# A change to a kernel

A Trainium2 kernel in Tile for eight cores. Each change is traced through the code before it is run; then its result is given, and at the end why.

## The inputs

From the reference program:

~~~python
kernel_name = 'mk_conv_preact_d2_conv_nchw64_r2_238195'
~~~

The reference program's inputs, by name, type and shape, before any split over the cores:

~~~text
x: bfloat16 [4, 32, 128, 128]
L0_conv_W_in: bfloat16 [255, 32]
L0_conv_W_dw: bfloat16 [85, 1, 3, 3]
L0_conv_fft_weight: bfloat16 [85, 1, 1, 8, 5]
L0_conv_W_out: bfloat16 [32, 85]
L1_conv_W_in: bfloat16 [255, 32]
L1_conv_W_dw: bfloat16 [85, 1, 3, 3]
L1_conv_fft_weight: bfloat16 [85, 1, 1, 8, 5]
L1_conv_W_out: bfloat16 [32, 85]
~~~

## The kernel

This version passes the check below.

~~~python
import numpy as np
import ml_dtypes
import concourse.bass as bass
import concourse.tile as tile
from contextlib import ExitStack
from concourse import mybir
from concourse.libnrt import get_dma_mask_from_physical, logical_to_physical_core_id, PhysicalAddress
BF = mybir.dt.bfloat16
F32 = mybir.dt.float32
U32 = mybir.dt.uint32
AF = mybir.ActivationFunctionType
ALU = mybir.AluOpType
HID, DIM = 85, 32
GN_EPS = 1e-5
def input_shard_spec():
    return {"x": (("core_a", "core_b"), None, "hbm", None)}
def _dft():
    rows, widx = [], []
    hh, ww = np.meshgrid(np.arange(8), np.arange(8), indexing="ij")
    for v in range(5):
        for u in range(8):
            if v in (0, 4):
                if u > 4:
                    continue
                ids = [(u, v)] if u in (0, 4) else [(u, v), (8 - u, v)]
            else:
                ids = [(u, v)]
            ph = 2 * np.pi * (u * hh + v * ww) / 8
            c, s = np.cos(ph), np.sin(ph)
            for b in ((c,) if (v in (0, 4) and u in (0, 4)) else (c, s)):
                rows.append((b / np.linalg.norm(b)).reshape(64))
                widx.append(ids)
    F = np.array(rows)
    assert F.shape == (64, 64) and np.allclose(F @ F.T, np.eye(64))
    S = np.zeros((40, 64))
    for f, ids in enumerate(widx):
        for (u, v) in ids:
            S[u * 5 + v, f] += 1.0 / len(ids)
    return F, S
def _consts():
    F, S = _dft()
    A = np.zeros((8, 2, 8, 2, 64))
    for p in range(2):
        A[:, p, :, p, :] = F.reshape(64, 8, 8).transpose(1, 2, 0)
    A = A.reshape(128, 128)
    cb = np.zeros((128, 512))
    cb[:, 0:128] = np.eye(128)
    cb[:, 128:256] = A
    cb[:, 256:384] = A.T
    cb[0:40, 384:448] = S
    cb[0:40, 448:512] = S
    k = np.arange(128)
    cf = (k[:, None] % 32 == k[None, :] % 32).astype(np.float32) / 16384.0
    return cb.astype(ml_dtypes.bfloat16), cf
def _peer(arm, r):
    me = arm.logical
    phys = logical_to_physical_core_id(me - me % 8 + r, arm.node_id_4)
    pa = PhysicalAddress.from_phys(phys, node_id=arm.node_id_4)
    return dict(pid=pa.pnc, routing_id=pa.rid, dma_engine_mask=get_dma_mask_from_physical(arm.pa.phys, phys))
def _engines(mask):
    return bin(mask).count("1")
def kernel(tc, ins, outs):
    nc = tc.nc
    cb_np, cf_np = _consts()
    cb_d = nc.inline_tensor(cb_np, name="cb")
    cf_d = nc.inline_tensor(cf_np, name="cf")
    x, out = ins["x"], outs[0]
    ET = mybir.EngineType
    GROUPS = [list(range(8))]
    with ExitStack() as es:
        pool = es.enter_context(tc.sbuf_pool(name="c", bufs=1))
        work = es.enter_context(tc.sbuf_pool(name="w", bufs=4))
        psA = es.enter_context(tc.psum_pool(name="pa", bufs=4))
        psB = es.enter_context(tc.psum_pool(name="pb", bufs=4))
        dram = es.enter_context(tc.tile_pool(name="d", bufs=1, space=bass.MemoryType.DRAM))
        es.enter_context(tc.manual_schedule(engines={ET.PE, ET.Activation, ET.DVE}))
        XB0 = pool.tile([128, 2, 1024], BF, name="XB0")
        XP = [pool.tile([128, 18, 130], BF, name=f"XP{l}") for l in range(2)]
        XS = [pool.tile([128, 2, 2, 512], BF, name=f"XS{l}") for l in range(2)]
        XH = [pool.tile([128, 2, 2, 4, 128], BF, name=f"XH{l}") for l in range(2)]
        HX = [pool.tile([128, 128], BF, name=f"HX{l}") for l in range(2)]
        st = [pool.tile([128, 2, n], F32, name=f"st{n}") for n in (2, 4)]
        sx = [pool.tile([128, 2, n], F32, name=f"sx{n}") for n in (2, 4)]
        X2 = pool.tile([128, 4, 512], BF, name="X2")
        obuf = [dram.tile([4, DIM, 2, 4, 512], BF, name=f"obuf{q}") for q in range(4)]
        cb = pool.tile([128, 512], BF, name="cbs")
        comb = pool.tile([128, 128], F32, name="cfs")
        msk = pool.tile([128, 2], F32, name="msks")
        mhalf = pool.tile([128, 1], F32, name="mhalf")
        for kr in range(2):
            nc.sync.dma_start(out=XB0[:, kr, :], in_=x[0, :, :, :].rearrange("c (j k r) w -> k j c (r w)", j=4, k=2)[kr])
        nc.scalar.dma_start(out=cb[:], in_=cb_d[:])
        def load(l, q):
            W_in, W_dw, W_ff, W_out = (ins[f"L{l}_conv_{n}"] for n in ("W_in", "W_dw", "fft_weight", "W_out"))
            win = pool.tile([HID, 3, DIM], BF, name=f"win{l}")
            q.dma_start(out=win[:], in_=W_in[:, :].rearrange("(t o) c -> o t c", t=3))
            wdw = pool.tile([HID, 9], BF, name=f"wdw{l}")
            q.dma_start(out=wdw[:], in_=W_dw[:, :, :, :].rearrange("o u a b -> o (u a b)"))
            wff = pool.tile([HID, 40], BF, name=f"wff{l}")
            q.dma_start(out=wff[:], in_=W_ff[:, :, :, :, :].rearrange("o u t a b -> o (u t a b)"))
            wou = pool.tile([DIM, HID], BF, name=f"wou{l}")
            q.dma_start(out=wou[:], in_=W_out[:, :])
            return win, wdw, wff, wou
        raw0 = load(0, nc.scalar)
        nc.sync.dma_start(out=comb[:], in_=cf_d[:])
        rows_j = x[0, :, :, :].rearrange("c (j r) w -> r j c w", j=4)
        nc.sync.dma_start(out=XP[0][32:128, 0, 1:129], in_=rows_j[15, 0:3])
        nc.sync.dma_start(out=XP[0][0:96, 17, 1:129], in_=rows_j[0, 1:4])
        raw1 = load(1, nc.sync)
        for l in range(2):
            nc.gpsimd.memset(HX[l][:].bitcast(U32), 0)
        nc.gpsimd.memset(mhalf[:], -0.5)
        I, A, AT, E = cb[:, 0:128], cb[:, 128:256], cb[:, 256:384], cb[0:40, 384:512]
        def bank(p=None):
            return psB.tile([128, 512], F32, name="b")
        def expand(l, raw):
            win, wdw, _, _ = raw
            rep = pool.tile([HID, 3, 4, DIM], BF, name=f"rep{l}")
            nc.gpsimd.tensor_copy(out=rep[:], in_=win[:].unsqueeze(2).broadcast_to([HID, 3, 4, DIM]))
            dia = pool.tile([HID, 9, HID], BF, name=f"dia{l}")
            nc.gpsimd.tensor_tensor(out=dia[:], in0=I[0:HID, 0:HID].unsqueeze(1).broadcast_to([HID, 9, HID]),
                                    in1=wdw[:].unsqueeze(2).broadcast_to([HID, 9, HID]), op=ALU.mult)
            return rep, dia
        def weights(l, raw, exp):
            _, _, wff, wou = raw
            rep, dia = exp
            lt = [rep[:, t].rearrange("o g c -> o (g c)") for t in range(3)]
            r = {}
            pt = bank()
            for t in range(2):
                nc.tensor.matmul(pt[:, HID * t:HID * t + HID], lt[1 + t], I[0:HID, 0:HID], start=True, stop=True)
            nc.tensor.matmul(pt[0:HID, 200:200 + DIM], wou[:], I[0:DIM, 0:DIM], start=True, stop=True)
            nc.tensor.matmul(pt[0:40, 240:240 + HID], wff[:], I[0:HID, 0:HID], start=True, stop=True)
            r["wfg"] = pool.tile([128, 2, HID], F32, name=f"wfg{l}")
            nc.scalar.activation(out=r["wfg"][:], in_=pt[:, 0:2 * HID].rearrange("p (t o) -> p t o", t=2), func=AF.Copy)
            wft = pool.tile([40, HID], BF, name=f"wft{l}")
            nc.vector.tensor_copy(out=wft[:], in_=pt[0:40, 240:240 + HID])
            r["wo"] = pool.tile([HID, DIM], BF, name=f"wo{l}")
            nc.vector.tensor_copy(out=r["wo"][:], in_=pt[0:HID, 200:200 + DIM])
            r["wc"] = pool.tile([128, 9, HID], F32, name=f"wc{l}")
            for t0, n in ((0, 6), (6, 3)):
                pt = bank()
                nc.tensor.matmul(pt[:, 0:n * HID], lt[0], dia[:, t0:t0 + n].rearrange("o t k -> o (t k)"), start=True, stop=True)
                nc.scalar.activation(out=r["wc"][:, t0:t0 + n], in_=pt[:, 0:n * HID].rearrange("p (t o) -> p t o", o=HID), func=AF.Copy)
            pt = bank()
            nc.tensor.matmul(pt[:, 0:HID], E, wft[:], start=True, stop=True)
            r["wr"] = pool.tile([128, HID], F32, name=f"wr{l}")
            nc.vector.tensor_copy(out=r["wr"][:], in_=pt[:, 0:HID])
            r["dc"] = pool.tile([HID, 1], F32, name=f"dc{l}")
            nc.vector.tensor_copy(out=r["dc"][:], in_=wff[:, 0:1])
            return r
        def exchange(l, edges):
            n = 2 + 2 * l
            with tc.collective(replica_groups=GROUPS, shared_outs=[sx[l][:], HX[l][:]], sems=2, stream=f"pair{l}") as cc:
                for arm in tc.SwitchCoreId([ET.Pool]):
                    rank = arm.logical % 8
                    t = _peer(arm, rank ^ 1)
                    e = _engines(t["dma_engine_mask"])
                    if l == 0:
                        nc.gpsimd.memset(msk[:, 0:1], float(rank % 2))
                        nc.gpsimd.memset(msk[:, 1:2], float(1 - rank % 2))
                    for src, dst in edges(rank % 2):
                        cc.remote_dma(dst, src, remote_sem=cc.sems[0], **t)
                    cc.remote_dma(sx[l][:], st[l][:], remote_sem=cc.sems[1], **t)
                    cc.wait_inc(cc.sems[1], e, acquire=[sx[l][:]])
                    cc.wait_inc(cc.sems[0], len(edges(rank % 2)) * e, acquire=[HX[l][:]])
        def affine(l, w):
            n = 2 + 2 * l
            ps = bank()
            nc.tensor.matmul(ps[:, 0:2 * n], comb[:], st[l][:].rearrange("p a n -> p (a n)"), start=True, stop=False)
            nc.tensor.matmul(ps[:, 0:2 * n], comb[:], sx[l][:].rearrange("p a n -> p (a n)"), start=False, stop=True)
            m = pool.tile([128, 2], F32, name=f"mm{l}")
            nc.vector.tensor_reduce(out=m[:], in_=ps[:, 0:2 * n].rearrange("p (a n) -> p a n", a=2), axis=mybir.AxisListType.X, op=ALU.add)
            v = pool.tile([128, 2], F32, name=f"vv{l}")
            nc.vector.scalar_tensor_tensor(out=v[:, 0:1], in0=m[:, 0:1], scalar=m[:, 0:1], in1=m[:, 1:2], op0=ALU.mult, op1=ALU.subtract, reverse1=True)
            nc.vector.tensor_scalar(out=v[:, 1:2], in0=v[:, 0:1], scalar1=0.0, scalar2=GN_EPS, op0=ALU.max, op1=ALU.add)
            s = pool.tile([128, 1], F32, name=f"sc{l}")
            nc.gpsimd.tensor_tensor(out=s[:], in0=v[:, 1:2], in1=mhalf[:], op=ALU.pow)
            mhl = pool.tile([128, 2], BF, name=f"mhl{l}")
            nc.vector.tensor_scalar(out=mhl[:, 0:1], in0=m[:, 0:1], scalar1=-1.0, scalar2=None, op0=ALU.mult)
            nc.vector.scalar_tensor_tensor(out=mhl[:, 1:2], in0=m[:, 0:1], scalar=-1.0, in1=mhl[:, 0:1], op0=ALU.mult, op1=ALU.subtract)
            wg = pool.tile([128, HID], BF, name=f"wge{l}")
            nc.scalar.activation(out=wg[:], in_=w["wfg"][:, 1], func=AF.Copy, scale=s[:])
            wf = pool.tile([128, HID], BF, name=f"wfe{l}")
            nc.vector.tensor_scalar(out=wf[:], in0=w["wfg"][:, 0], scalar1=s[:], scalar2=None, op0=ALU.mult)
            wc = pool.tile([128, 9, HID], BF, name=f"wce{l}")
            nc.scalar.activation(out=wc[:, 0:4], in_=w["wc"][:, 0:4], func=AF.Copy, scale=s[:])
            nc.vector.tensor_scalar(out=wc[:, 4:9], in0=w["wc"][:, 4:9], scalar1=s[:], scalar2=None, op0=ALU.mult)
            mp = pool.tile([128, 2], F32, name=f"mp{l}")
            nc.gpsimd.tensor_tensor(out=mp[:], in0=m[:, 0:1].broadcast_to([128, 2]), in1=msk[:], op=ALU.mult)
            for i, p0, row in ((0, 0, 0), (1, 96, 17)):
                nc.gpsimd.tensor_scalar(out=XP[l][p0:p0 + 32, row, 1:129], in0=HX[l][p0:p0 + 32, :],
                                        scalar1=msk[p0:p0 + 32, i:i + 1], scalar2=mp[p0:p0 + 32, 1 - i:2 - i], op0=ALU.mult, op1=ALU.add)
            nc.gpsimd.tensor_copy(out=XP[l][:, :, 0:130:129], in_=m[:, 0:1].unsqueeze(1).broadcast_to([128, 18, 2]))
            return dict(w, wfe=wf, wge=wg, wce=wc, mhl=mhl, m=m)
        def gate_bias(l, w):
            pb = psA.tile([128, 512], F32, name="cv")
            for i in range(2):
                nc.tensor.matmul(pb[0:HID, 0:1], w["wge"][0:32, :], w["mhl"][0:32, i:i + 1], start=(i == 0), stop=(i == 1), tile_position=(0, 0))
            w["bg"] = pool.tile([HID, 1], F32, name=f"bg{l}")
            nc.vector.tensor_copy(out=w["bg"][:], in_=pb[0:HID, 0:1])
        def conv_bias(l, w):
            pb = psA.tile([128, 512], F32, name="cv")
            for i in range(2):
                nc.tensor.matmul(pb[0:HID, 0:1], w["wfe"][0:32, :], w["mhl"][0:32, i:i + 1], start=(i == 0), stop=(i == 1), tile_position=(0, 0))
            for t in range(9):
                for i in range(2):
                    nc.tensor.matmul(pb[0:HID, 1:2], w["wce"][0:32, t, :], w["mhl"][0:32, i:i + 1],
                                     start=(t == 0 and i == 0), stop=(t == 8 and i == 1), tile_position=(0, 0))
            w["bc"] = pool.tile([HID, 1], F32, name=f"bc{l}")
            pc = pool.tile([HID, 2], F32, name=f"pc{l}")
            nc.vector.tensor_copy(out=pc[:], in_=pb[0:HID, 0:2])
            nc.vector.scalar_tensor_tensor(out=w["bc"][:], in0=pc[:, 0:1], scalar=w["dc"][:], in1=pc[:, 1:2], op0=ALU.mult, op1=ALU.add)
        def transform(l, kr, hh):
            p0 = bank()
            for s in range(4):
                nc.tensor.matmul(p0[:, 128 * s:128 * s + 128], XS[l][:, kr, hh, 128 * s:128 * s + 128], I, start=True, stop=True)
            xt = work.tile([128, 4, 128], BF, name="xt")
            nc.scalar.activation(out=xt[:].rearrange("p s n -> p (s n)"), in_=p0[:], func=AF.Copy)
            p1 = bank()
            for s in range(4):
                nc.tensor.matmul(p1[:, 128 * s:128 * s + 128], xt[:, s, :], A, start=True, stop=True)
            nc.scalar.activation(out=XH[l][:, kr, hh].rearrange("p s n -> p (s n)"), in_=p1[:], func=AF.Copy)
        def mix(l, w, kr, hh):
            pts = [bank() for _ in range(4)]
            for s in range(4):
                for j in range(4):
                    nc.tensor.matmul(pts[j][:, HID * s:HID * s + HID], XH[l][32 * j:32 * j + 32, kr, hh, s, :], w["wfe"][32 * j:32 * j + 32, :],
                                     start=True, stop=True, tile_position=(32 * j, 0))
            v2 = work.tile([128, 4, 4, HID], BF, name="v2")
            for j in range(4):
                nc.vector.tensor_tensor(out=v2[:, j], in0=pts[j][:, 0:4 * HID].rearrange("p (s o) -> p s o", s=4),
                                        in1=w["wr"][:].unsqueeze(1).broadcast_to([128, 4, HID]), op=ALU.mult)
            return v2
        def gate(l, w, g, ge, pair):
            a, b = g
            pts = {j: bank() for j in pair}
            for j in pair:
                P = slice(32 * j, 32 * j + 32)
                rhs = XS[0][P, a, b, :] if l == 0 else XP[1][P, 1 + 8 * a + 4 * b:5 + 8 * a + 4 * b, 1:129]
                o = pts[j][0:HID, :] if l == 0 else pts[j][0:HID, :].rearrange("p (r w) -> p r w", w=128)
                nc.tensor.matmul(o, w["wge"][P, :], rhs, start=True, stop=True, tile_position=(32 * j, 0))
            for j in pair:
                nc.scalar.activation(out=ge[:, j, :], in_=pts[j][0:HID, :], func=AF.Gelu, bias=w["bg"][:])
        def conv(l, w, g, cvs, taps):
            a, b = g
            for t in taps:
                dy, dx = t // 3, t % 3
                for j in range(4):
                    P = slice(32 * j, 32 * j + 32)
                    if l == 0:
                        rhs = XP[0][P, 8 * a + dy:8 * a + dy + 8, 64 * b + dx:64 * b + dx + 64].rearrange("p r (s w) -> p s r w", w=16)
                        o = cvs[j][0:HID, :].rearrange("p (s r w) -> p s r w", s=4, w=16)
                    else:
                        rhs = XP[1][P, 8 * a + 4 * b + dy:8 * a + 4 * b + dy + 4, dx:dx + 128]
                        o = cvs[j][0:HID, :].rearrange("p (r w) -> p r w", w=128)
                    nc.tensor.matmul(o, w["wce"][P, t, :], rhs, start=(t == 0), stop=False, tile_position=(32 * j, 0))
        def inverse(l, w, g, cvs, v2s, ge):
            a, b = g
            fu = work.tile([HID, 4, 512], BF, name="fu")
            for j in range(4):
                if l == 0:
                    for s in range(4):
                        nc.tensor.matmul(cvs[j][0:HID, 128 * s:128 * s + 128], v2s[0][:, j, s, :], AT, start=False, stop=(s == 3))
                else:
                    o = cvs[j][0:HID, :].rearrange("p (r s w) -> p s r w", s=8, w=16)
                    for s in range(8):
                        nc.tensor.matmul(o[:, s], v2s[s // 4][:, j, s % 4, :], AT[:, 64 * b:64 * b + 64], start=False, stop=(s == 7))
                if j % 2 == 0:
                    nc.vector.scalar_tensor_tensor(out=fu[:, j, :], in0=cvs[j][0:HID, :], scalar=w["bc"][:], in1=ge[:, j, :], op0=ALU.add, op1=ALU.mult)
                else:
                    tm = work.tile([HID, 512], BF, name="tm")
                    nc.scalar.activation(out=tm[:], in_=cvs[j][0:HID, :], func=AF.Identity, bias=w["bc"][:])
                    nc.vector.tensor_tensor(out=fu[:, j, :], in0=tm[:], in1=ge[:, j, :], op=ALU.mult)
            return fu
        def wout(l, w, q, g, fu):
            a, b = g
            po = bank()
            for j in range(4):
                nc.tensor.matmul(po[32 * j:32 * j + 32, :], w["wo"][:], fu[:, j, :], start=True, stop=True, tile_position=(0, 32 * j))
            if l == 0:
                nc.vector.scalar_tensor_tensor(out=XS[1][:, a, b, :], in0=po[:], scalar=1.0, in1=XS[0][:, a, b, :], op0=ALU.mult, op1=ALU.add,
                                               accum_out=st[1][:, 0, q:q + 1])
                jk = work.tile([128, 512], BF, name="jk")
                nc.scalar.activation(out=jk[:], in_=XS[1][:, a, b, :], func=AF.Square, accum_out=st[1][:, 1, q:q + 1])
                strips = XS[1][:, a, b, :].rearrange("p (s r w) -> p r s w", s=4, w=16)
                nc.gpsimd.tensor_copy(out=XP[1][:, 1 + 8 * a:9 + 8 * a, 1 + 64 * b:65 + 64 * b].rearrange("p r (s w) -> p r s w", w=16), in_=strips)
                if a == 0:
                    nc.sync.dma_start(out=XP[1][0:96, 17, 1 + 64 * b:65 + 64 * b], in_=strips[32:128, 0])
                else:
                    nc.sync.dma_start(out=XP[1][32:128, 0, 1 + 64 * b:65 + 64 * b], in_=strips[0:96, 7])
            else:
                nc.vector.tensor_tensor(out=X2[:, q, :].rearrange("p (r w) -> p r w", w=128), in0=po[:].rearrange("p (r w) -> p r w", w=128),
                                        in1=XP[1][:, 1 + 8 * a + 4 * b:5 + 8 * a + 4 * b, 1:129], op=ALU.add)
                nc.sync.dma_start(out=out[0, :, 0:64, :].rearrange("c (j q r) w -> q j c (r w)", j=4, q=4)[q], in_=X2[:, q, :])
        G = ((0, 0), (0, 1), (1, 0), (1, 1))
        def layer(l, w, fill, tail):
            new = lambda n: work.tile([HID, 4, 512], BF, name=n)
            ge = new("ge")
            gate(l, w, G[0], ge, (0, 1))
            gate_bias_done = None
            v2 = {}
            v2[0] = mix(l, w, *G[0])
            gate(l, w, G[0], ge, (2, 3))
            if l == 1:
                v2[1] = mix(l, w, *G[1])
            conv_bias(l, w)
            prev = None
            for q, g in enumerate(G):
                nxt = q + 1 < 4
                k = q + 1 + l
                if k < 4:
                    v2[k] = mix(l, w, *G[k])
                cvs = [psA.tile([128, 512], F32, name="cv") for _ in range(4)]
                conv(l, w, g, cvs, range(0, 4))
                if nxt:
                    gn = new("ge")
                    gate(l, w, G[q + 1], gn, (0, 1))
                conv(l, w, g, cvs, range(4, 7))
                if nxt:
                    gate(l, w, G[q + 1], gn, (2, 3))
                conv(l, w, g, cvs, range(7, 9))
                fu = inverse(l, w, g, cvs, [v2[q]] if l == 0 else [v2[2 * g[0]], v2[2 * g[0] + 1]], ge)
                if prev is not None:
                    wout(l, w, q - 1, G[q - 1], prev)
                for f in fill[q]:
                    f()
                prev = fu
                if nxt:
                    ge = gn
            wout(l, w, 3, G[3], prev)
            for f in tail:
                f()
        exp0 = expand(0, raw0)
        for kr in range(2):
            jk = work.tile([128, 1024], BF, name="jq")
            nc.scalar.activation(out=jk[:], in_=XB0[:, kr, :], func=AF.Square, accum_out=st[0][:, 1, kr:kr + 1])
            nc.vector.tensor_copy(out=XS[0][:, kr].rearrange("p h (s r w) -> p r (h s) w", s=4, w=16),
                                  in_=XB0[:, kr, :].rearrange("p (r s w) -> p r s w", s=8, w=16))
            jk = work.tile([128, 1024], BF, name="jr")
            nc.vector.tensor_scalar(out=jk[:], in0=XB0[:, kr, :], scalar1=1.0, scalar2=0.0, op0=ALU.mult, op1=ALU.add, accum_out=st[0][:, 0, kr:kr + 1])
            nc.gpsimd.tensor_copy(out=XP[0][:, 1 + 8 * kr:9 + 8 * kr, 1:129], in_=XB0[:, kr, :].rearrange("p (r w) -> p r w", w=128))
        exchange(0, lambda odd: [(XB0[0:32, 0, 0:128], HX[0][96:128, :])] if odd else [(XB0[96:128, 1, 896:1024], HX[0][0:32, :])])
        w0 = weights(0, raw0, exp0)
        transform(0, 0, 0)
        transform(0, 0, 1)
        w0 = affine(0, w0)
        exp1 = expand(1, raw1)
        gate_bias(0, w0)
        box = {}
        def prep1():
            box["w"] = weights(1, raw1, exp1)
        T = lambda l, g: (lambda: transform(l, *g))
        layer(0, w0, [[T(0, G[2])], [T(0, G[3])], [prep1, T(1, G[0])], [T(1, G[1])]], [])
        def edges1(odd):
            return [(XP[1][0:32, 1, 1:129], HX[1][96:128, :])] if odd else [(XP[1][96:128, 16, 1:129], HX[1][0:32, :])]
        exchange(1, edges1)
        transform(1, *G[2])
        w1 = affine(1, box["w"])
        gate_bias(1, w1)
        transform(1, *G[3])
        layer(1, w1, [[]] * 4, [])
        with tc.collective(replica_groups=GROUPS, shared_outs=[o[:] for o in obuf], sems=4, stream="gather") as cc:
            for arm in tc.SwitchCoreId([ET.Pool]):
                rank = arm.logical % 8
                if rank:
                    t = _peer(arm, 0)
                    for q in range(4):
                        cc.remote_dma(obuf[q][rank // 2, :, rank % 2].rearrange("c j n -> j c n"), X2[:, q, :], remote_sem=cc.sems[q], **t)
                else:
                    cc.wait_entry_barrier(synchronizes=[o[:] for o in obuf])
                    tot = 0
                    for r in range(1, 8):
                        src = logical_to_physical_core_id(arm.logical + r, arm.node_id_4)
                        tot += _engines(get_dma_mask_from_physical(src, arm.pa.phys))
                    for q in range(4):
                        cc.wait_inc(cc.sems[q], tot, acquire=[obuf[q][:]])
                        dst = out[:, :, :, :].rearrange("b c (f j q r) w -> q (b c) (f j) (r w)", f=2, j=4, q=4)[q]
                        src = obuf[q][:].rearrange("b c f j n -> (b c) (f j) n")
                        nc.gpsimd.dma_start(out=dst[32:128], in_=src[32:128])
                        nc.gpsimd.dma_start(out=dst[0:32, 4:8], in_=src[0:32, 4:8])
~~~

## The check

Each version is built for the chip and then run in the instruction-level simulator with its race detector on. The run must end, and the outputs must be finite and agree with the reference within bounds. A version can fail by a data race, a semaphore race, a deadlock, NaN or inf, wrong values, a read of memory that it has not written, or a refusal by the build. The simulator fills memory that was never written with NaN and refuses most reads of bytes that still belong to an earlier tile. Tile gives a tile its slot at its first write; tiles of one tag take their slots in the order in which the code first writes them, while other ready work may be reordered; a deadlock over slots is found when the kernel is built. The race detector takes semaphore waits and drains, with what follows from them, as order. Queue order serves between TensorE's matmuls and transposes, except in the row-tile case below; on another engine it does not order a compute instruction's write after an earlier compute instruction's read, whatever the distance. It also counts as data races, when nothing orders them, two engines on one PSUM bank and 32-partition quadrant, reads included; two matmuls from different row tiles of one tiling mode into one bank and quadrant; and two Pool instructions in which different Q7 cores both read or both write the same 16 partitions, the cores being counted from each operand's start partition. A wait on an engine's compute instruction covers its earlier compute instructions. Most reads of SBUF or PSUM bytes last written under another tensor's name are refused, padding included.

## Change 1, to the kernel above

~~~diff
--- before.py
+++ after.py
@@ -73,7 +73,7 @@
         psA = es.enter_context(tc.psum_pool(name="pa", bufs=4))
         psB = es.enter_context(tc.psum_pool(name="pb", bufs=4))
         dram = es.enter_context(tc.tile_pool(name="d", bufs=1, space=bass.MemoryType.DRAM))
-        es.enter_context(tc.manual_schedule(engines={ET.PE, ET.Activation, ET.DVE}))
+        es.enter_context(tc.manual_schedule(engines={ET.PE, ET.Activation, ET.DVE, ET.Pool}))
         XB0 = pool.tile([128, 2, 1024], BF, name="XB0")
         XP = [pool.tile([128, 18, 130], BF, name=f"XP{l}") for l in range(2)]
         XS = [pool.tile([128, 2, 2, 512], BF, name=f"XS{l}") for l in range(2)]
@@ -102,6 +102,9 @@
             q.dma_start(out=wou[:], in_=W_out[:, :])
             return win, wdw, wff, wou
         raw0 = load(0, nc.scalar)
+        one = pool.tile([128, 1], F32, name="one")
+        nc.vector.memset(one[:], 0.0)
+        nc.scalar.activation(out=one[:], in_=one[:], func=AF.Gelu)
         nc.sync.dma_start(out=comb[:], in_=cf_d[:])
         rows_j = x[0, :, :, :].rearrange("c (j r) w -> r j c w", j=4)
         nc.sync.dma_start(out=XP[0][32:128, 0, 1:129], in_=rows_j[15, 0:3])
@@ -111,8 +114,8 @@
             nc.gpsimd.memset(HX[l][:].bitcast(U32), 0)
         nc.gpsimd.memset(mhalf[:], -0.5)
         I, A, AT, E = cb[:, 0:128], cb[:, 128:256], cb[:, 256:384], cb[0:40, 384:512]
-        def bank(p=None):
-            return psB.tile([128, 512], F32, name="b")
+        def bank(a=False):
+            return psA.tile([128, 512], F32, name="cv") if a else psB.tile([128, 512], F32, name="b")
         def expand(l, raw):
             win, wdw, _, _ = raw
             rep = pool.tile([HID, 3, 4, DIM], BF, name=f"rep{l}")
@@ -121,34 +124,40 @@
             nc.gpsimd.tensor_tensor(out=dia[:], in0=I[0:HID, 0:HID].unsqueeze(1).broadcast_to([HID, 9, HID]),
                                     in1=wdw[:].unsqueeze(2).broadcast_to([HID, 9, HID]), op=ALU.mult)
             return rep, dia
-        def weights(l, raw, exp):
+        def weights_a(l, raw, exp):
             _, _, wff, wou = raw
             rep, dia = exp
             lt = [rep[:, t].rearrange("o g c -> o (g c)") for t in range(3)]
             r = {}
-            pt = bank()
+            pt = bank(l == 0)
             for t in range(2):
                 nc.tensor.matmul(pt[:, HID * t:HID * t + HID], lt[1 + t], I[0:HID, 0:HID], start=True, stop=True)
             nc.tensor.matmul(pt[0:HID, 200:200 + DIM], wou[:], I[0:DIM, 0:DIM], start=True, stop=True)
             nc.tensor.matmul(pt[0:40, 240:240 + HID], wff[:], I[0:HID, 0:HID], start=True, stop=True)
-            r["wfg"] = pool.tile([128, 2, HID], F32, name=f"wfg{l}")
-            nc.scalar.activation(out=r["wfg"][:], in_=pt[:, 0:2 * HID].rearrange("p (t o) -> p t o", t=2), func=AF.Copy)
             wft = pool.tile([40, HID], BF, name=f"wft{l}")
             nc.vector.tensor_copy(out=wft[:], in_=pt[0:40, 240:240 + HID])
             r["wo"] = pool.tile([HID, DIM], BF, name=f"wo{l}")
             nc.vector.tensor_copy(out=r["wo"][:], in_=pt[0:HID, 200:200 + DIM])
-            r["wc"] = pool.tile([128, 9, HID], F32, name=f"wc{l}")
-            for t0, n in ((0, 6), (6, 3)):
-                pt = bank()
-                nc.tensor.matmul(pt[:, 0:n * HID], lt[0], dia[:, t0:t0 + n].rearrange("o t k -> o (t k)"), start=True, stop=True)
-                nc.scalar.activation(out=r["wc"][:, t0:t0 + n], in_=pt[:, 0:n * HID].rearrange("p (t o) -> p t o", o=HID), func=AF.Copy)
-            pt = bank()
+            r["wfg"] = pool.tile([128, 2, HID], F32, name=f"wfg{l}")
+            nc.scalar.activation(out=r["wfg"][:], in_=pt[:, 0:2 * HID].rearrange("p (t o) -> p t o", t=2), func=AF.Copy)
+            pt = bank(l == 0)
             nc.tensor.matmul(pt[:, 0:HID], E, wft[:], start=True, stop=True)
             r["wr"] = pool.tile([128, HID], F32, name=f"wr{l}")
             nc.vector.tensor_copy(out=r["wr"][:], in_=pt[:, 0:HID])
             r["dc"] = pool.tile([HID, 1], F32, name=f"dc{l}")
             nc.vector.tensor_copy(out=r["dc"][:], in_=wff[:, 0:1])
             return r
+        def weights_b(l, exp, r):
+            rep, dia = exp
+            r["wc"] = pool.tile([128, 9, HID], F32, name=f"wc{l}")
+            for t0, n in ((0, 6), (6, 3)):
+                pt = bank(l == 0)
+                nc.tensor.matmul(pt[:, 0:n * HID], rep[:, 0].rearrange("o g c -> o (g c)"), dia[:, t0:t0 + n].rearrange("o t k -> o (t k)"),
+                                 start=True, stop=True)
+                if t0 == 0:
+                    nc.scalar.activation(out=r["wc"][:, t0:t0 + n], in_=pt[:, 0:n * HID].rearrange("p (t o) -> p t o", o=HID), func=AF.Copy)
+                else:
+                    nc.vector.tensor_copy(out=r["wc"][:, t0:t0 + n], in_=pt[:, 0:n * HID].rearrange("p (t o) -> p t o", o=HID))
         def exchange(l, edges):
             n = 2 + 2 * l
             with tc.collective(replica_groups=GROUPS, shared_outs=[sx[l][:], HX[l][:]], sems=2, stream=f"pair{l}") as cc:
@@ -164,10 +173,13 @@
                     cc.remote_dma(sx[l][:], st[l][:], remote_sem=cc.sems[1], **t)
                     cc.wait_inc(cc.sems[1], e, acquire=[sx[l][:]])
                     cc.wait_inc(cc.sems[0], len(edges(rank % 2)) * e, acquire=[HX[l][:]])
-        def affine(l, w):
+        def own_stats(l):
             n = 2 + 2 * l
             ps = bank()
             nc.tensor.matmul(ps[:, 0:2 * n], comb[:], st[l][:].rearrange("p a n -> p (a n)"), start=True, stop=False)
+            return ps
+        def affine(l, w, ps):
+            n = 2 + 2 * l
             nc.tensor.matmul(ps[:, 0:2 * n], comb[:], sx[l][:].rearrange("p a n -> p (a n)"), start=False, stop=True)
             m = pool.tile([128, 2], F32, name=f"mm{l}")
             nc.vector.tensor_reduce(out=m[:], in_=ps[:, 0:2 * n].rearrange("p (a n) -> p a n", a=2), axis=mybir.AxisListType.X, op=ALU.add)
@@ -194,44 +206,50 @@
             nc.gpsimd.tensor_copy(out=XP[l][:, :, 0:130:129], in_=m[:, 0:1].unsqueeze(1).broadcast_to([128, 18, 2]))
             return dict(w, wfe=wf, wge=wg, wce=wc, mhl=mhl, m=m)
         def gate_bias(l, w):
-            pb = psA.tile([128, 512], F32, name="cv")
+            pb = bank()
             for i in range(2):
                 nc.tensor.matmul(pb[0:HID, 0:1], w["wge"][0:32, :], w["mhl"][0:32, i:i + 1], start=(i == 0), stop=(i == 1), tile_position=(0, 0))
             w["bg"] = pool.tile([HID, 1], F32, name=f"bg{l}")
             nc.vector.tensor_copy(out=w["bg"][:], in_=pb[0:HID, 0:1])
         def conv_bias(l, w):
-            pb = psA.tile([128, 512], F32, name="cv")
-            for i in range(2):
-                nc.tensor.matmul(pb[0:HID, 0:1], w["wfe"][0:32, :], w["mhl"][0:32, i:i + 1], start=(i == 0), stop=(i == 1), tile_position=(0, 0))
+            pb = bank()
+            nc.tensor.matmul(pb[0:HID, 0:2], w["wfe"][0:32, :], w["mhl"][0:32, :], start=True, stop=True, tile_position=(0, 0))
             for t in range(9):
-                for i in range(2):
-                    nc.tensor.matmul(pb[0:HID, 1:2], w["wce"][0:32, t, :], w["mhl"][0:32, i:i + 1],
-                                     start=(t == 0 and i == 0), stop=(t == 8 and i == 1), tile_position=(0, 0))
+                nc.tensor.matmul(pb[0:HID, 2:4], w["wce"][0:32, t, :], w["mhl"][0:32, :], start=(t == 0), stop=(t == 8), tile_position=(0, 0))
+            pc = pool.tile([HID, 2], F32, name=f"pc{l}")
+            nc.vector.tensor_reduce(out=pc[:], in_=pb[0:HID, 0:4].rearrange("p (a b) -> p a b", b=2), axis=mybir.AxisListType.X, op=ALU.add)
             w["bc"] = pool.tile([HID, 1], F32, name=f"bc{l}")
-            pc = pool.tile([HID, 2], F32, name=f"pc{l}")
-            nc.vector.tensor_copy(out=pc[:], in_=pb[0:HID, 0:2])
             nc.vector.scalar_tensor_tensor(out=w["bc"][:], in0=pc[:, 0:1], scalar=w["dc"][:], in1=pc[:, 1:2], op0=ALU.mult, op1=ALU.add)
-        def transform(l, kr, hh):
-            p0 = bank()
+        def evac(o, i, dve):
+            if dve:
+                nc.vector.tensor_copy(out=o, in_=i)
+            else:
+                nc.scalar.activation(out=o, in_=i, func=AF.Copy)
+        xts = {}
+        def trans_a(l, g, dve=False, a=False):
+            kr, hh = g
+            p0 = bank(a)
             for s in range(4):
                 nc.tensor.matmul(p0[:, 128 * s:128 * s + 128], XS[l][:, kr, hh, 128 * s:128 * s + 128], I, start=True, stop=True)
-            xt = work.tile([128, 4, 128], BF, name="xt")
-            nc.scalar.activation(out=xt[:].rearrange("p s n -> p (s n)"), in_=p0[:], func=AF.Copy)
-            p1 = bank()
+            xt = xts[l, g] = work.tile([128, 4, 128], BF, name="xt")
+            evac(xt[:].rearrange("p s n -> p (s n)"), p0[:], dve)
+        def trans_b(l, g, dve=False, a=False):
+            kr, hh = g
+            xt = xts[l, g]
+            p1 = bank(a)
             for s in range(4):
                 nc.tensor.matmul(p1[:, 128 * s:128 * s + 128], xt[:, s, :], A, start=True, stop=True)
-            nc.scalar.activation(out=XH[l][:, kr, hh].rearrange("p s n -> p (s n)"), in_=p1[:], func=AF.Copy)
-        def mix(l, w, kr, hh):
-            pts = [bank() for _ in range(4)]
+            evac(XH[l][:, kr, hh].rearrange("p s n -> p (s n)"), p1[:], dve)
+        def mix(l, w, g, v2, pair):
+            kr, hh = g
+            pts = {j: bank() for j in pair}
             for s in range(4):
-                for j in range(4):
+                for j in pair:
                     nc.tensor.matmul(pts[j][:, HID * s:HID * s + HID], XH[l][32 * j:32 * j + 32, kr, hh, s, :], w["wfe"][32 * j:32 * j + 32, :],
                                      start=True, stop=True, tile_position=(32 * j, 0))
-            v2 = work.tile([128, 4, 4, HID], BF, name="v2")
-            for j in range(4):
+            for j in pair:
                 nc.vector.tensor_tensor(out=v2[:, j], in0=pts[j][:, 0:4 * HID].rearrange("p (s o) -> p s o", s=4),
                                         in1=w["wr"][:].unsqueeze(1).broadcast_to([128, 4, HID]), op=ALU.mult)
-            return v2
         def gate(l, w, g, ge, pair):
             a, b = g
             pts = {j: bank() for j in pair}
@@ -266,7 +284,7 @@
                     o = cvs[j][0:HID, :].rearrange("p (r s w) -> p s r w", s=8, w=16)
                     for s in range(8):
                         nc.tensor.matmul(o[:, s], v2s[s // 4][:, j, s % 4, :], AT[:, 64 * b:64 * b + 64], start=False, stop=(s == 7))
-                if j % 2 == 0:
+                if j not in ((1,) if l == 0 else (1, 3)):
                     nc.vector.scalar_tensor_tensor(out=fu[:, j, :], in0=cvs[j][0:HID, :], scalar=w["bc"][:], in1=ge[:, j, :], op0=ALU.add, op1=ALU.mult)
                 else:
                     tm = work.tile([HID, 512], BF, name="tm")
@@ -292,45 +310,36 @@
             else:
                 nc.vector.tensor_tensor(out=X2[:, q, :].rearrange("p (r w) -> p r w", w=128), in0=po[:].rearrange("p (r w) -> p r w", w=128),
                                         in1=XP[1][:, 1 + 8 * a + 4 * b:5 + 8 * a + 4 * b, 1:129], op=ALU.add)
-                nc.sync.dma_start(out=out[0, :, 0:64, :].rearrange("c (j q r) w -> q j c (r w)", j=4, q=4)[q], in_=X2[:, q, :])
         G = ((0, 0), (0, 1), (1, 0), (1, 1))
-        def layer(l, w, fill, tail):
-            new = lambda n: work.tile([HID, 4, 512], BF, name=n)
-            ge = new("ge")
-            gate(l, w, G[0], ge, (0, 1))
-            gate_bias_done = None
-            v2 = {}
-            v2[0] = mix(l, w, *G[0])
-            gate(l, w, G[0], ge, (2, 3))
-            if l == 1:
-                v2[1] = mix(l, w, *G[1])
-            conv_bias(l, w)
+        def layer(l, w, before, after):
+            new = lambda: work.tile([HID, 4, 512], BF, name="ge")
+            ge = [new() for _ in range(1)]
+            v2 = [work.tile([128, 4, 4, HID], BF, name="v2")]
+            gate(l, w, G[0], ge[0], (0, 1))
+            mix(l, w, G[0], v2[0], (0, 1))
+            jobs = [lambda: gate(l, w, G[0], ge[0], (2, 3)), lambda: mix(l, w, G[0], v2[0], (2, 3)), lambda: conv_bias(l, w)]
             prev = None
             for q, g in enumerate(G):
-                nxt = q + 1 < 4
-                k = q + 1 + l
-                if k < 4:
-                    v2[k] = mix(l, w, *G[k])
+                if q + 1 < 4:
+                    ge.append(new())
+                    v2.append(work.tile([128, 4, 4, HID], BF, name="v2"))
+                    for p in ((0, 1), (2, 3)):
+                        jobs += [lambda p=p: gate(l, w, G[q + 1], ge[q + 1], p), lambda p=p: mix(l, w, G[q + 1], v2[q + 1], p)]
                 cvs = [psA.tile([128, 512], F32, name="cv") for _ in range(4)]
-                conv(l, w, g, cvs, range(0, 4))
-                if nxt:
-                    gn = new("ge")
-                    gate(l, w, G[q + 1], gn, (0, 1))
-                conv(l, w, g, cvs, range(4, 7))
-                if nxt:
-                    gate(l, w, G[q + 1], gn, (2, 3))
-                conv(l, w, g, cvs, range(7, 9))
-                fu = inverse(l, w, g, cvs, [v2[q]] if l == 0 else [v2[2 * g[0]], v2[2 * g[0] + 1]], ge)
+                n = len(jobs)
+                for t in range(9):
+                    while jobs and (n - len(jobs)) * 8 <= t * n:
+                        jobs.pop(0)()
+                    conv(l, w, g, cvs, [t])
+                for f in before[q]:
+                    f()
+                fu = inverse(l, w, g, cvs, [v2[q]] if l == 0 else [v2[2 * g[0]], v2[2 * g[0] + 1]], ge[q])
                 if prev is not None:
                     wout(l, w, q - 1, G[q - 1], prev)
-                for f in fill[q]:
+                for f in after[q]:
                     f()
                 prev = fu
-                if nxt:
-                    ge = gn
             wout(l, w, 3, G[3], prev)
-            for f in tail:
-                f()
         exp0 = expand(0, raw0)
         for kr in range(2):
             jk = work.tile([128, 1024], BF, name="jq")
@@ -339,27 +348,35 @@
                                   in_=XB0[:, kr, :].rearrange("p (r s w) -> p r s w", s=8, w=16))
             jk = work.tile([128, 1024], BF, name="jr")
             nc.vector.tensor_scalar(out=jk[:], in0=XB0[:, kr, :], scalar1=1.0, scalar2=0.0, op0=ALU.mult, op1=ALU.add, accum_out=st[0][:, 0, kr:kr + 1])
-            nc.gpsimd.tensor_copy(out=XP[0][:, 1 + 8 * kr:9 + 8 * kr, 1:129], in_=XB0[:, kr, :].rearrange("p (r w) -> p r w", w=128))
         exchange(0, lambda odd: [(XB0[0:32, 0, 0:128], HX[0][96:128, :])] if odd else [(XB0[96:128, 1, 896:1024], HX[0][0:32, :])])
-        w0 = weights(0, raw0, exp0)
-        transform(0, 0, 0)
-        transform(0, 0, 1)
-        w0 = affine(0, w0)
+        trans_a(0, G[0], False, True)
+        trans_a(0, G[1], True, True)
+        w0 = weights_a(0, raw0, exp0)
+        trans_b(0, G[0], False, False)
+        trans_b(0, G[1], True, False)
+        ps0 = own_stats(0)
+        weights_b(0, exp0, w0)
+        for kr in range(2):
+            nc.vector.tensor_copy(out=XP[0][:, 1 + 8 * kr:9 + 8 * kr, 1:129], in_=XB0[:, kr, :].rearrange("p (r w) -> p r w", w=128))
+        w0 = affine(0, w0, ps0)
         exp1 = expand(1, raw1)
         gate_bias(0, w0)
+        TA = lambda l, g: (lambda: trans_a(l, G[g]))
+        TB = lambda l, g: (lambda: trans_b(l, G[g]))
         box = {}
-        def prep1():
-            box["w"] = weights(1, raw1, exp1)
-        T = lambda l, g: (lambda: transform(l, *g))
-        layer(0, w0, [[T(0, G[2])], [T(0, G[3])], [prep1, T(1, G[0])], [T(1, G[1])]], [])
-        def edges1(odd):
-            return [(XP[1][0:32, 1, 1:129], HX[1][96:128, :])] if odd else [(XP[1][96:128, 16, 1:129], HX[1][0:32, :])]
-        exchange(1, edges1)
-        transform(1, *G[2])
-        w1 = affine(1, box["w"])
+        def prep_a():
+            box["w"] = weights_a(1, raw1, exp1)
+        def prep_b():
+            weights_b(1, exp1, box["w"])
+        trans_a(0, G[2])
+        layer(0, w0, [[TB(0, 2), TA(0, 3)], [TB(0, 3)], [prep_b, TA(1, 0)], [TB(1, 0), TA(1, 1)]],
+              [[], [prep_a], [], [TB(1, 1), TA(1, 2)]])
+        exchange(1, lambda odd: [(XP[1][0:32, 1, 1:129], HX[1][96:128, :])] if odd else [(XP[1][96:128, 16, 1:129], HX[1][0:32, :])])
+        trans_a(1, G[3])
+        ps1 = own_stats(1)
+        w1 = affine(1, box["w"], ps1)
         gate_bias(1, w1)
-        transform(1, *G[3])
-        layer(1, w1, [[]] * 4, [])
+        layer(1, w1, [[TB(1, 2), TB(1, 3)], [], [], []], [[]] * 4)
         with tc.collective(replica_groups=GROUPS, shared_outs=[o[:] for o in obuf], sems=4, stream="gather") as cc:
             for arm in tc.SwitchCoreId([ET.Pool]):
                 rank = arm.logical % 8
@@ -374,6 +391,7 @@
                         src = logical_to_physical_core_id(arm.logical + r, arm.node_id_4)
                         tot += _engines(get_dma_mask_from_physical(src, arm.pa.phys))
                     for q in range(4):
+                        nc.gpsimd.dma_start(out=out[0, :, 0:64, :].rearrange("c (j q r) w -> q j c (r w)", j=4, q=4)[q], in_=X2[:, q, :])
                         cc.wait_inc(cc.sems[q], tot, acquire=[obuf[q][:]])
                         dst = out[:, :, :, :].rearrange("b c (f j q r) w -> q (b c) (f j) (r w)", f=2, j=4, q=4)[q]
                         src = obuf[q][:].rearrange("b c f j n -> (b c) (f j) n")
~~~

### Trace

1. Hunks in order.
- `manual_schedule` gains `ET.Pool`, so Pool keeps program order.
- New tile `one` gets a DVE memset and an in-place Gelu.
- `bank(a)` picks tag "cv" (psA) or "b" (psB).
- `weights` splits into `weights_a`/`weights_b`. The DVE reads now precede the ACT read, and the second wc piece goes to DVE.
- `affine` splits off `own_stats`, which leaves a PSUM group open.
- `gate_bias`/`conv_bias` move to psB, and `conv_bias` uses columns 0:2 and 2:4 with a reduce.
- `transform` becomes `trans_a`/`trans_b` through `xts`, and `mix` works by pairs.
- `inverse` changes which j go through ACT.
- The own-result store leaves `wout`.
- `layer` gets a job list.
- The XP[0] interior copy moves from Pool to DVE.
- The store of X2 goes into rank 0's gather arm on Pool.

2. `one`: DVE writes [128,1] F32, then ACT reads and writes it under the same name. Nobody uses the result. There is no unwritten read; the growth is one small tile.

3. Do the jobs bind the wrong q? `lambda p=p: gate(l, w, G[q + 1], ge[q + 1], p)` looks q up late. At layer entry q=0, n=3+4=7. At t=0 one job pops, then 8<=0 fails. At t=8 the test is popped*8 <= 56, true up to popped=7, so the list empties. For q=1 and q=2, n=4: t=0 pops one, t=2 the second, t=4 the third, t=6 the fourth. At q=3, n=0 and `while jobs` ends at once. Every job runs within its own trip, so late binding gives the intended q. `conv_bias`, the third job, runs before `inverse` of q=0 reads `w["bc"]`.

4. Is XH written before `mix` reads it?
- Layer 0: G0 and G1 come from `trans_b` ahead of the layer. `trans_a(0, G[2])` precedes the layer, TB(0,2) is in before[0], and the mix of G2 is a job of q=1. TA(0,3) is in before[0], TB(0,3) in before[1], and the mix of G3 runs at q=2.
- Layer 1 sources: XS[1] G0 is written by `wout` in trip 1 and read by TA(1,0) in before[2]. G1 is written in trip 2 and read in before[3]. G2 is written in trip 3 before after[3] runs TA(1,2). G3 is written by the last `wout`, and `trans_a(1, G[3])` follows the layer.
- TB(1,0) is in before[3], TB(1,1) in after[3], and TB(1,2), TB(1,3) in before[0] of layer 1, where mixes of G2 and G3 are jobs of q=1 and q=2.

The `xts` keys are (l, tuple) on both sides. No read comes early.

5. v2 and ge: layer 1 at q=0 needs v2[0] and v2[1] in `inverse`; the mixes of G1 are jobs of q=0 and have run. q=2 needs v2[2] and v2[3]; the mix of G3 is a job of q=2. Each tag has 4 slots with 4 tiles per layer, and creation order equals first-write order. Layer 1's first v2 takes the slot whose last reader was layer 0's inverse q=0, earlier in PE order. `xt` has at most two or three live tiles in 4 slots.

6. PSUM slots. On psA, two `trans_a`, two `weights_a` and two `weights_b` tiles cycle through 4 slots, each read right after it is written. The four cvs then wait only for earlier readers. On psB, `ps0` is held from `own_stats(0)` to `affine`; between them `weights_b` uses psA. Each gate or mix pair takes two banks and its readers follow directly, so a cycle would need a reader later in program order than the writer waiting for its slot. None exists. `ps1` is closed by `affine` at once.

7. Accumulation bits. `own_stats` starts a group with `start=True, stop=False`, and `affine` finishes it with `start=False`. The Trainium skill's PSUM page says another start in the same bank and quadrant would destroy the sum; the bank stays held, so none arrives. In `conv_bias`, columns 0:2 are finished before `start=(t == 0)` clears the bits; that clears no data, and columns 2:4 accumulate on t=1..8. The reduce over b yields wfe·(hi+lo) and the sum over taps, the two old values. All are row tile 0 in one bank.

8. Bank conflicts. In `weights_a`, DVE and ACT read one `pt`; Tile serializes two engines on a same-bank tensor, so only the order changed. Mix and gate give each j its own bank, as do the cvs. A reused slot waits for its reader, which waited for the matmul. `evac` on DVE reads one PSUM input, which is legal; bf16 goes to SBUF.

9. `weights_b` adds `r["wc"]` to the dictionary before `affine` reads it: layer 0 directly, layer 1 by prep_a in after[1], then prep_b in before[2]. `exp1` is made before layer 0. `rep` and `dia` are written on Pool, and PE waits for them.

10. XP[0] interior on DVE: rows 1..16, columns 1:129, three dimensions, before the conv. The DMAs write rows 0 and 17, and Pool writes columns 0 and 129 plus the halo rows. The bytes are disjoint, and the conv waits on all writers. XB0 is only read after its load, so the remote DMA reading it has no writer against it.

11. Pool in program order: memsets, `expand(0)`, `exchange(0)`, affine's operations, `expand(1)`, strip copies, `exchange(1)`, affine, gather. Does an exchange wait for a later Pool instruction? `exchange(0)` needs XB0 and st[0], from DMA, ACT and DVE; st[0] is written before any instruction that waits for sx. `exchange(1)` needs XP[1] and st[1], both from layer 0. Both partners run the same order and send before `wait_inc`. No cycle.

12. Q7 cores: `tensor_scalar` at p0=96 writes XP row 17 with cores counted from 96, then `tensor_copy(out=XP[l][:, :, 0:130:129]` writes those partitions with cores counted from 0. Could the fixed order expose this? The bytes differ (columns 1:129 against 0 and 129), and both instructions are unchanged. `mp` reads msk over all partitions and the 96 form reads msk again, but it consumes `mp`, so a wait lies between. The write pair is not shown to be ordered by any line; whether disjoint bytes count is not settled by the printed code. This stays a small risk.

13. Gather: only rank 0 now stores X2 into `out[0, :, 0:64, :]`. X2 is written by DVE under its own name, and Tile makes the DMA wait. The remaining stores are `dst[32:128]` (batches 1..3) and `dst[0:32, 4:8]` (the lower half of batch 0), disjoint from it. The four sems and `tot` are unchanged. Other ranks previously stored only a fragment of their own `out`, so a complete result was rank 0's alone.

14. `inverse` with l=0 sends only j=1 through ACT; both branches compute (cv+bc)*ge. `tm` keeps its slots.

15. Weighing: data order, slots, PSUM groups and the collectives all close. The riskiest new access is the own_stats group kept open across `weights_b`, closed by its bank staying held. The residue is the Q7 pair of step 12. The forecast is a pass.

Verdict before the run: it passes the check (chance of passing: 77 in 100).

### Result

The version passed the check.

## Why change 1 passed

A near version read memory that it had not written, or went out of bounds:

~~~text
concourse.bass_interp.WorkerFailure: Worker process crashed during simulation: 1 (exit code 1), 2 (exit code 1), 3 (exit code 1), 4 (exit code 1), 5 (exit code 1), 6 (exit code 1), 7 (exit code 1), 8 (exit code 1)
Worker 1 raised RuntimeError: Attempt to read data for sbuf tensor XS1_114 (id: 10) accessed memory that's uninitialized
(The other workers' errors are in this exception's `raised`, and on stderr.)
~~~

From that version to this one (the hunks that bear on the fault; 2 others are left out):

~~~diff
--- before.py
+++ after.py
@@ -381,6 +370,6 @@
             weights_b(1, exp1, box["w"])
         trans_a(0, G[2])
-        layer(0, w0, [[TB(0, 2), TA(0, 3)], [TB(0, 3), TA(1, 0)], [prep_b, TB(1, 0), TA(1, 1)], [TB(1, 1), TA(1, 2)]],
-              [[], [prep_a], [], [TB(1, 2)]])
+        layer(0, w0, [[TB(0, 2), TA(0, 3)], [TB(0, 3)], [prep_b, TA(1, 0)], [TB(1, 0), TA(1, 1)]],
+              [[], [prep_a], [], [TB(1, 1), TA(1, 2)]])
         exchange(1, lambda odd: [(XP[1][0:32, 1, 1:129], HX[1][96:128, :])] if odd else [(XP[1][96:128, 16, 1:129], HX[1][0:32, :])])
         trans_a(1, G[3])
~~~

The place easiest to break is the lead of layer 1's transforms over layer 0. `trans_a(1, ...)` reads `XS[l][:, kr, hh, ...]`, and XS[1] is written only by `wout`, one trip late: in trip q `wout(l, w, q - 1, G[q - 1], prev)` writes group q-1, so group 0 in trip 1, group 1 in trip 2, group 2 in trip 3, and `wout(l, w, 3, G[3], prev)` writes group 3 after the loop. Inside a trip the code runs `for f in before[q]`, then `inverse`, then `wout`, then `for f in after[q]`. So an entry of before[q] may read only groups up to q-2, and one of after[q] up to q-1.

This version keeps that: TA(1,0) in before[2], TA(1,1) in before[3], TA(1,2) in after[3], `trans_a(1, G[3])` after `layer(0, ...)`.

The near version had TA(1,0) in before[1], TA(1,1) in before[2] and TA(1,2) in before[3], each ahead of the `wout` of the same trip. Its message, "sbuf tensor XS1_114 ... uninitialized", names that tensor; the read is likely TA(1,0), the first of the three. The order comes from the code. The check's text gives the rule that never-written memory counts as NaN and that such a read fails the version. Nothing writes the group earlier, so no dependency could delay the read.

The trace in hindsight. The forecast was right. Step 4 decided it: it puts each XS[1] write in its trip and each TA after it, and these recount correctly. Step 3's job counts (7, then 4 popped at t=0, 2, 4, 6) and step 6's six "cv" tiles also hold. Step 15 named the own_stats group as the riskiest access; the near run shows that the XS[1] order of step 4 was the fragile part. Step 12 stayed open, resting on whether disjoint bytes count for the two Pool writes; the pass shows that no race was reported in this run, and says nothing of a chip.

To carry over. When software-pipelined work is moved between the slots before and after a loop's delayed writer, list for each moved read the trip in which its group is first written and its place inside that trip.
